# A change to a kernel

A Trainium2 kernel in raw Bass. Each change is traced through the code before it is run; then its result is given, and at the end why.

## The inputs

From the reference program:

~~~python
kernel_name = 'mk_early_fusion_d1_tok_img768_r4_1ec06c'
~~~

The reference program's inputs, by name, type and shape:

~~~text
x: float32 [32, 3, 224, 224]
txt: float32 [32, 77, 192]
L0_tok_W: float32 [192, 768]
L0_tok_b: float32 [192]
L0_attn_qkv_w: float32 [576, 192]
L0_attn_proj_w: float32 [192, 192]
L0_attn_proj_b: float32 [192]
L0_attn_rpe_w: float32 [16, 8]
L0_ffn_w1: float32 [512, 192, 16]
L0_ffn_w2: float32 [192, 512, 16]
~~~

## The kernel

This version passes the check below. Parts that the changes do not touch are left out, as marked.

~~~python
from contextlib import ExitStack
import numpy as np
import concourse.bass as bass
from concourse import mybir
F32 = mybir.dt.float32
F16 = mybir.dt.float16
I32 = mybir.dt.int32
ALU = mybir.AluOpType
ACT = mybir.ActivationFunctionType
AX_X = mybir.AxisListType.X
P = 128
B = 32
N_IMG = 196
N_TXT = 77
N = N_IMG + N_TXT
C = 192
H = 12
D = C // H
HC = C // 2
KP = 6
GRID = int(N ** 0.5)
NG = GRID * GRID
SKIP = N - NG
TT = 91
NT = N // TT
HID = 512
HB = HID // P
NCP = 16
# ... lines 29 to 31 left out
NX = N + 4
GW = 2 * N
ATT_TILES = 27
S_BUF = 3
E_BUF = 4
SLOTS = (12, 16, 16)
NSLOT = sum(SLOTS)
N_CONST = 16 * 10
SLOT0 = (0, 12, 28)
MAGIC = 1.5 * 2.0 ** 23
H_KNOT = 8.0 / 13.0
XSCALE = 1.0 / (4.0 * H_KNOT)
XBIAS = (4.0 / H_KNOT + 3.0) / 4.0 - 0.5
XLO, XHI = -0.5, 19.0 / 4.0 - 0.5
EPS = 1e-5
VS = 8192.0
EXP_BITS = 0x7F800000
QSCALE = D ** -0.5
N_CD, N_CA = 21, 9
W1_PIECE, W2_PIECE = 4, 8
N_PIECE = 24 // W1_PIECE + NCP * HB // W2_PIECE
N_WEXP = 6
N_LN = 9
N_FIX = 3 * 24 + 3
def att_tile(u):
    g, r = divmod(u, 9)
    return (4 * g + r // 2, r % 2) if r < 8 else (g, None)
def fixes_before(u):
    g, r = divmod(u, 9)
    return g * 25 + 3 * r
JOBS = ([("tok", t) for t in range(NT)] + [("yT", t) for t in range(NT)] + [("qk", j) for j in range(4)]
        + [("v", t) for t in range(NT)] + [("oT", t) for t in range(3)] + [("proj", t) for t in range(NT)]
        + [("zT", t) for t in range(NT)])
JOB = {job: j for j, job in enumerate(JOBS)}
EVAC_BY = {"tok": "dve", "yT": "act", "qk": "act", "v": "act", "oT": "act", "proj": "dve", "zT": "act"}
def evac_engine(job):
    if job[0] == "qk" and job[1] >= 2:
        return "dve"
    return EVAC_BY[job[0]]
def evac_count(j):
    e = evac_engine(JOBS[j])
    return e, sum(evac_engine(x) == e for x in JOBS[:j + 1])
N_EVAC = {e: sum(evac_engine(x) == e for x in JOBS) for e in ("act", "dve")}
def plan_front():
    s = [(("tok", t), 2.0) for t in range(NT)] + [(("ln", 0), 5.0)]
    s += [(("yT", t), 0.7) for t in range(NT)] + [(("qk", j), 1.0) for j in range(4)]
    s += [(("v", t), 0.7) for t in range(NT)]
    for u in range(ATT_TILES + 2):
        if u < ATT_TILES:
            s.append((("scores", u), 0.8))
        if 1 <= u <= ATT_TILES:
            s.append((("pT", u - 1), 0.4))
        if u >= 2:
            s.append((("pv", u - 2), 0.8))
    s.append((("norm", 0), 3.0))
    s += [(("oT", t), 0.5) for t in range(3)] + [(("proj", t), 0.7) for t in range(NT)]
    s += [(("ln", 1), 5.0)] + [(("zT", t), 0.5) for t in range(NT)]
    return s
def plan_prep(g):
    order = ["d0", "d1", "d2", "a0", "a1", "a2", "a3", "d3", "d4", "a4", "d5", "d6", "d7", "d8", "d9",
             "d10", "d11", "d12", "a5", "d13", "a6", "d14", "d15", "a7", "d16", "a8", "d17", "d18", "d19", "d20"]
    return [(("prep", g, o), 0.4) for o in order]
def plan_back():
    s = plan_prep(0)
    s += [(("slot", 0, k), 2.7) for k in range(SLOTS[0])]
    s += [(("hidden", b), 0.5) for b in range(HB)] + plan_prep(1)
    for k in range(SLOTS[1]):
        s.append((("slot", 1, k), 1.15))
        if k == 2:
            s += plan_prep(2)
    s += [(("slot", 2, k), 1.15) for k in range(SLOTS[2])]
    s += [(("ffn_out", 0), 0.5)] + [(("res", t), 0.5) for t in range(NT)]
    return s
def merge(front, back):
    tf, tb = sum(w for _, w in front), sum(w for _, w in back)
    keyed, at = [], 0.0
    for n, (s, w) in enumerate(front):
        keyed.append((at / tf, 1, n, s, "f"))
        at += w
    at = 0.0
    for n, (s, w) in enumerate(back):
        keyed.append((at / tb, 0, n, s, "b"))
        at += w
    return [(side, s) for _, _, _, s, side in sorted(keyed, key=lambda k: k[:3])]
def plan_body(has_front, has_back):
    f = plan_front() if has_front else []
    b = plan_back() if has_back else []
    m = merge(f, b)
    return m + ([("f", ("keep", 0))] if has_front else [])
def build(nc, xT, txt, tok_w, tok_b, wqkv, wproj, proj_b, rpe, w1, w2, ident_in, mask_in, small_in, sel_in, out):
    with ExitStack() as ctx:
        def sb(name, shape, dt=F32):
            return ctx.enter_context(nc.sbuf_tensor(name, shape, dt))
        def sem(name):
            return ctx.enter_context(nc.semaphore(name))
# ... lines 127 to 138 left out
        small = sb("small", [P, 8])
        x_sb = sb("x_sb", [P, KP, N_IMG])
        h_sb = sb("h_sb", [TT, NT, C])
# ... lines 142 to 146 left out
        yT = sb("yT", [HC, 2, N])
# ... lines 148 to 152 left out
        pT = sb("pT_sb", [TT, 2, 3 * P])
# ... lines 154 to 158 left out
        oT = yT
        x1 = sb("x1", [P, GW])
        x2 = sb("x2", [P, HB, N])
        vtmp = sb("vtmp", [P, 4, GW])
        val = sb("val", [P, 2, 4, 2, GW], F16)
        idx = sb("idx", [P, 2, 4, GW], F16)
# ... lines 165 to 168 left out
        g_ = sb("g_", [P, GW])
        ta = sb("ta", [P, GW])
        ty = sb("ty", [P, GW])
        mask = sb("mask", [P, 2, GW], F16)
        basis = sb("basis", [P, E_BUF, 2, GW], F16)
        yf = sb("yf", [P, 2, N])
        o_sb = sb("o_sb", [TT, NT, C])
        pf = [ctx.enter_context(nc.psum_tensor(f"pf{b}", [P, 512], F32)) for b in range(HB)]
        ps = [ctx.enter_context(nc.psum_tensor(f"ps{b}", [P, 512], F32)) for b in range(2)]
        pt = ctx.enter_context(nc.psum_tensor("pt", [P, 512], F32))
        po = ctx.enter_context(nc.psum_tensor("po", [P, 512], F32))
# ... lines 180 to 189 left out
        s_wlo = sem("s_wlo")
# ... lines 191 to 193 left out
        s_txt = sem("s_txt")
# ... lines 195 to 198 left out
        s_ln = sem("s_ln")
# ... lines 200 to 203 left out
        s_keep = sem("s_keep")
# ... lines 205 to 215 left out
        s_cd = sem("s_cd")
        s_ca = sem("s_ca")
        s_basis = sem("s_basis")
# ... lines 219 to 221 left out
        s_rT = sem("s_rT")
        s_res = sem("s_res")
        def wait(eng, s, value):
            if isinstance(value, int) and value <= 0:
                return
            eng.wait_ge(s, value)
        def first(img):
            return isinstance(img, int) and img == 0
        def apart(eng):
            eng.nop(nofuse=True)
        def wait_job(eng, img, j):
            e, n = evac_count(j)
            wait(eng, s_evac[e], img * N_EVAC[e] + n)
# ... lines 235 to 243 left out
        def stage(n, src):
            flat = val[:, n % 2, :, :, :].rearrange("p a b c -> p (a b c)").bitcast(F32)
            a, b = src.shape[1:]
            return flat[:, 0:a * b].rearrange("p (a b) -> p a b", a=a)
        def cols(t):
            return slice(TT * t, TT * t + TT)
        block = ctx.enter_context(nc.Block())
        def run(eng, do_front, do_back, between=None):
            def body(i, has_front, has_back):
                for side, step in plan_body(has_front, has_back):
                    if side == "f":
                        do_front(i, step)
                    else:
                        do_back(i - 1, step)
            body(0, True, False)
            if between:
                between()
            body(1, True, True)
            with eng.Fori(2, B) as i:
                body(i, True, True)
            body(B, False, True)
        @block.sync
        def _(eng):
            for dst, src in ((tokw_sb, tok_w), (tokb_sb, tok_b), (wqkv_sb, wqkv), (wproj_sb, wproj),
                             (projb_sb, proj_b), (rpe_sb, rpe), (ident, ident_in), (masks, mask_in), (small, small_in),
                             (sel, sel_in)):
                dst_ap = dst[tuple(slice(None) for _ in dst.shape)]
                eng.dma_start(dst_ap, src).then_inc(s_const, 16)
            def load(i):
                eng.dma_start(x_sb[:, :, :], xT[i]).then_inc(s_x, 16)
            def load_txt(i):
                eng.dma_start(h_sb[TT - N_TXT:TT, 2, :], txt[i]).then_inc(s_txt, 16)
            load(0)
            load_txt(0)
            eng.dma_start(w1_32[:, :, :], w1).then_inc(s_wffn, 16)
            eng.dma_start(w2_32[:, :, :], w2).then_inc(s_wffn, 16)
            def body(i, has_next, has_back):
                if has_next:
                    eng.wait_ge(s_job, (i - 1) * len(JOBS) + NT)
                    load(i)
                    eng.wait_ge(s_keep, i)
                    load_txt(i)
                if has_back:
                    eng.wait_ge(s_res, (i - 1) * NT)
                    eng.dma_start(out[i - 2].rearrange("(t p) c -> p t c", p=TT), o_sb[:, :, :]).then_inc(s_out, 16)
            body(1, True, False)
            with eng.Fori(2, B) as i:
                body(i, True, True)
            body(B, False, True)
            body(B + 1, False, True)
            eng.wait_ge(s_out, 16 * B)
        @block.tensor
        def _(eng):
# ... lines 297 to 411 left out
            def back(i, step):
                kind = step[0]
                if kind == "slot":
                    _, g, k = step
                    n = SLOT0[g] + k
                    eng.wait_ge(s_basis, i * NSLOT + n + 1)
                    e = basis[:, n % E_BUF, :, :]
                    if g == 0 and k == 0:
                        wait(eng, s_ffn, i * 2)
                        wait(eng, s_res, i * NT)
                    if g == 1 and k == 0:
                        eng.wait_ge(s_hid, i * HB + 2)
                    for half in range(2):
                        hi, lo = (e[:, x, N * half:N * half + N] for x in range(2))
                        if g == 0:
                            c = 2 * k + half
                            for b in range(HB):
                                w_hi = w1_16[:, c, P * b:P * b + P]
                                w_lo = w1_16[:, c, HID + P * b:HID + P * b + P]
                                products = ((w_hi, hi), (w_hi, lo), (w_lo, hi))
                                for n_, (w, x) in enumerate(products):
                                    mm = nc.tensor.matmul(pf[b][:, 0:N], w, x, start=(c == 0 and n_ == 0),
                                                          stop=(c == 23 and n_ == 2))
                        else:
                            c = k * HB + 2 * (g - 1) + half
                            start, stop = g == 1 and k == 0 and half == 0, g == 2 and k == 15 and half == 1
                            w_hi, w_lo, w_both = (w2_16[:, c, P * x:P * x + P] for x in range(3))
                            products = ((0, w_hi, hi, start, False), (0, w_hi, lo, False, False),
                                        (0, w_lo, hi, False, stop), (1, w_both, hi, start, False),
                                        (1, w_both, lo, False, stop))
                            for m, w, x, first_mm, last_mm in products:
                                mm = nc.tensor.matmul(pf[m][:, 0:N], w, x, start=first_mm, stop=last_mm)
                    mm.then_inc(s_slot, 1)
                elif kind == "res":
                    t = step[1]
                    eng.wait_ge(s_ffn, i * 2 + 2)
                    eng.wait_ge(s_hid, i * HB + HB)
                    if t == 2:
                        eng.wait_ge(s_res, i * NT + 1)
                    dst = pf[2 + t % 2]
                    nc.tensor.matmul(dst[0:TT, 0:P], yf[:, 0, cols(t)], ident[:, :], start=True, stop=True)
                    mm = nc.tensor.matmul(dst[0:TT, P:C], yf[:, 1, cols(t)], sel[:, :], start=True, stop=True)
                    mm.then_inc(s_rT, 1)
            eng.wait_ge(s_const, N_CONST)
            run(eng, front, back, lambda: eng.wait_ge(s_wlo, N_PIECE))
        @block.scalar
        def _(eng):
            act = nc.scalar.activation
            def front(i, step):
# ... lines 461 to 474 left out
                elif kind == "oT":
# ... lines 476 to 478 left out
                    else:
                        act(oT[:, :, 0:SKIP], src[0:HC, 0:2 * P].rearrange("p (c n) -> p c n", c=2)[:, :, 0:SKIP],
                            ACT.Copy).then_inc(s_evac["act"], 1)
                elif kind == "zT":
                    if t == 0:
                        wait(eng, s_cd, (i - 1) * 3 * N_CD + 3)
                    act(x1[:, :].rearrange("p (c n) -> p c n", c=2)[:, :, cols(t)],
                        src[:, 0:2 * TT].rearrange("p (c n) -> p c n", c=2), ACT.Copy,
                        bias=XBIAS, scale=XSCALE).then_inc(s_evac["act"], 1)
                elif kind == "scores":
                    u = t
# ... lines 490 to 494 left out
                elif kind == "pT":
                    u = t
                    eng.wait_ge(s_ptr, i * ATT_TILES + u + 1)
                    if u >= 2:
                        eng.wait_ge(s_pv, i * ATT_TILES + u - 1)
                    act(pT[:, u % 2, :], pt[0:TT, 0:3 * P], ACT.Copy).then_inc(s_ptc, 1)
            def back(i, step):
                kind = step[0]
                if kind == "prep" and step[2][0] == "a":
                    g, o = step[1], int(step[2][1:])
                    base_d, base_a = (i * 3 + g) * N_CD, (i * 3 + g) * N_CA
                    s0, e1, e0, s1 = (vtmp[:, m, :] for m in range(4))
                    if o == 0:
                        eng.wait_ge(s_cd, base_d + 3)
                        act(ta[:, :], g_[:, :], ACT.Abs, scale=4.0).then_inc(s_ca, 1)
                    elif o == 1:
                        eng.wait_ge(s_ca, base_a + 1)
                        act(e0, ta[:, :], ACT.Copy, scale=-VS, bias=VS).then_inc(s_ca, 1)
                    elif o == 2:
                        act(s0, ta[:, :], ACT.Square, scale=-1.0, bias=1.0).then_inc(s_ca, 1)
                    elif o == 3:
                        act(ty[:, :], ta[:, :], ACT.Abs, scale=-1.0, bias=1.0).then_inc(s_ca, 1)
                    elif o == 4:
                        eng.wait_ge(s_cd, base_d + 5)
                        act(s1, e1, ACT.Square, scale=4.0).then_inc(s_ca, 1)
                    else:
                        m, d_op = ((0, 13), (2, 14), (3, 16), (1, 17))[o - 5]
                        eng.wait_ge(s_cd, base_d + d_op)
                        act(val[:, g % 2, m, 0, :], vtmp[:, m, :], ACT.Copy).then_inc(s_ca, 1)
                elif kind == "hidden":
                    b = step[1]
                    if b == 0:
                        eng.wait_ge(s_slot, i * NSLOT + SLOTS[0])
                        eng.wait_ge(s_cd, i * 3 * N_CD + 3)
                    act(x2[:, b, :], pf[b][:, 0:N], ACT.Identity, scale=wback[:, 0:1],
                        bias=small[:, 7:8]).then_inc(s_hid, 1)
                elif kind == "ffn_out":
                    eng.wait_ge(s_slot, (i + 1) * NSLOT)
                    wait(eng, s_rT, i * NT)
                    for m in range(2):
                        act(yf[:, m, :], pf[m][:, 0:N], ACT.Copy, scale=wback[:, 1:2]).then_inc(s_ffn, 1)
# ... lines 536 to 546 left out
            run(eng, front, back)
        @block.vector
        def _(eng):
            ve = nc.vector
            def front(i, step):
# ... lines 552 to 561 left out
                elif kind == "ln":
# ... lines 563 to 570 left out
                    for m in range(NT):
                        eng.wait_ge(s_ln, base + m + 1)
                        apart(eng)
                        ve.bn_aggr(mv[:, m, :], stats[:, m, :]).then_inc(s_ln, 1)
                    eng.wait_ge(s_rstd, i * 2 + t + 1)
                    if t == 1:
                        wait_job(eng, i, JOB[("yT", NT - 1)])
                    else:
                        if not first(i):
# ... lines 580 to 628 left out
                elif kind == "proj":
                    if t == 0:
                        eng.wait_ge(s_hb, i + 1)
                    ve.tensor_tensor(h_sb[:, t, :], src[0:TT, 0:C], h_sb[:, t, :], ALU.add).then_inc(s_evac["dve"], 1)
            def back(i, step):
                kind = step[0]
                if kind == "prep" and step[2][0] == "d":
# ... lines 636 to 639 left out
                    V = [vtmp[:, m, :] for m in range(4)]
                    s0, e1, e0, s1 = V
                    I = [idx[:, st, m, :] for m in range(4)]
                    ts, stt, tt = ve.tensor_scalar, ve.scalar_tensor_tensor, ve.tensor_tensor
                    if o == 0:
                        if g == 0:
                            wait_job(eng, i, JOB[("zT", NT - 1)])
                        else:
                            eng.wait_ge(s_hid, i * HB + 2 * g)
                        op = ts(x4, x4, XLO, XHI, ALU.max, ALU.min)
                    elif o == 1:
                        eng.wait_ge(s_cd, d + 1)
                        op = ts(I[0], x4, MAGIC, MAGIC, ALU.add, ALU.subtract)
                    elif o == 2:
                        eng.wait_ge(s_cd, d + 2)
                        op = tt(g_[:, :], x4, I[0], ALU.subtract)
                    elif o == 3:
                        eng.wait_ge(s_cd, d + 3)
                        op = ts(e1, g_[:, :], -0.25, 0.25, ALU.max, ALU.min)
                    elif o == 4:
                        eng.wait_ge(s_cd, d + 4)
                        op = stt(e1, e1, 2.0, g_[:, :], ALU.mult, ALU.subtract)
                    elif o in (5, 6, 7):
                        m = o - 4
                        op = stt(I[m], g_[:, :], 0.25 * m - 0.5, I[0], ALU.is_ge, ALU.add)
                    elif o == 8:
                        eng.wait_ge(s_ca, a + 4)
                        op = stt(ty[:, :], ty[:, :], -1.5, s0, ALU.add, ALU.mult)
                    elif o == 9:
                        op = stt(e0, s0, -3.0, e0, ALU.add, ALU.mult)
                    elif o == 10:
                        eng.wait_ge(s_cd, d + 9)
                        op = ts(ta[:, :], ty[:, :], -2.0 * VS, VS, ALU.mult, ALU.add)
                    elif o == 11:
                        op = ts(ty[:, :], ty[:, :], 2.0 * VS, 2.0 * VS, ALU.mult, ALU.add)
                    elif o == 12:
                        eng.wait_ge(s_cd, d + 11)
                        op = tt(V[0], ta[:, :], e0, ALU.subtract)
                    elif o == 13:
                        op = tt(V[2], ta[:, :], e0, ALU.add)
                    elif o == 14:
                        eng.wait_ge(s_ca, a + 5)
                        op = stt(e1, s1, -3.0, e1, ALU.add, ALU.mult)
                    elif o == 15:
                        eng.wait_ge(s_cd, d + 15)
                        op = stt(V[3], e1, 4.0 * VS, ty[:, :], ALU.mult, ALU.add)
                    elif o == 16:
                        op = stt(V[1], e1, -4.0 * VS, ty[:, :], ALU.mult, ALU.add)
                    else:
                        m = (0, 2, 3, 1)[o - 17]
                        eng.wait_ge(s_ca, a + 6 + o - 17)
                        op = tt(val[:, st, m, 1, :], V[m], val[:, st, m, 0, :], ALU.subtract)
                    op.then_inc(s_cd, 1)
                elif kind == "slot":
                    _, g, k = step
                    n = SLOT0[g] + k
                    st = g % 2
                    if k == 0:
                        eng.wait_ge(s_cd, (i * 3 + g + 1) * N_CD)
                    wait(eng, s_slot, i * NSLOT + n - E_BUF + 1)
                    e = basis[:, n % E_BUF, :, :]
                    mk = mask[:, n % 2, :]
                    parts = []
                    if g == 0:
                        for half in range(2):
                            c = 2 * k + half
                            if c < NCP:
                                m, scal, x0 = c % 4, float(c // 4 + (c % 4 > 0)), 0
                            else:
                                m, x0 = (c - NCP) % 4, N
                                base = 2 * ((c - NCP) // 4) + (m > 0)
                                scal = small[:, base:base + 1]
                            parts.append((slice(N * half, N * half + N), slice(x0, x0 + N), m, scal))
                    else:
                        m = k % 4
                        parts.append((slice(0, GW), slice(0, GW), m, float(k // 4 + (m > 0))))
# ... lines 716 to 762 left out
            run(eng, front, back)
        @block.gpsimd
        def _(eng):
            gp = nc.gpsimd
            def front(i, step):
                kind, t = step
                if kind == "ln":
                    base = (i * 2 + t) * N_LN
                    eng.wait_ge(s_ln, base + 6)
                    apart(eng)
                    gp.tensor_scalar(rstd[:, :], mv[:, :, 1], EPS, 1.0, ALU.add, ALU.mult).then_inc(s_var, 1)
                    eng.wait_ge(s_var, i * 2 + t + 1)
                    gp.tensor_tensor(rstd[:, :], rstd[:, :], small[0:TT, 6:7].broadcast_to([TT, NT]),
                                     ALU.pow).then_inc(s_rstd, 1)
                    if t == 0:
                        eng.wait_ge(s_ln, base + 9)
                        gp.tensor_tensor(h_sb[:, :, :], h_sb[:, :, :],
                                         projb_sb[:, :].unsqueeze(1).broadcast_to([TT, NT, C]),
                                         ALU.add).then_inc(s_hb, 1)
                    else:
                        for m in range(NT):
                            eng.wait_ge(s_ln, base + 6 + m + 1)
                            apart(eng)
                            gp.tensor_copy(z[:, m, C:256], z[:, m, P:C]).then_inc(s_dup, 1)
                elif kind == "keep":
                    wait(eng, s_res, i * NT)
                    apart(eng)
                    gp.tensor_copy(hres[:, :, :], h_sb[:, :, :]).then_inc(s_keep, 1)
            def back(i, step):
                pass
            eng.wait_ge(s_wmax, 2)
            gp.partition_all_reduce(wmax[:, 2:4], wmax[:, 0:2], P, bass.bass_isa.ReduceOp.max).then_inc(s_wall, 1)
            eng.wait_ge(s_const, N_CONST)
            run(eng, front, back)
def _bucket():
    alpha, beta, gamma = 1.9, 3.8, 15.2
    co = np.stack(np.meshgrid(np.arange(GRID), np.arange(GRID), indexing="ij"), -1).reshape(-1, 2).astype(np.float64)
    dis = np.round(np.sqrt(((co[:, None] - co[None]) ** 2).sum(-1)))
    far = np.minimum(np.round(alpha + np.log(np.maximum(dis, 1e-9) / alpha) / np.log(gamma / alpha) * (beta - alpha)),
                     beta).astype(np.int64)
    return np.where(dis <= alpha, np.round(dis).astype(np.int64), far)
def _constants():
# ... lines 805 to 808 left out
        for m, w, at in ((1, W1, 0), (2, W2, W1)):
# ... lines 810 to 812 left out
    small = np.zeros((P, 8), np.float32)
    for n in range(4):
        small[:64, n], small[64:, n] = n, n + 1
# ... lines 816 to 819 left out
    sel = np.tile(np.eye(64, dtype=np.float32), (2, 1))
    return np.eye(P, dtype=np.float32), masks, small, sel
def kernel(x, txt, L0_tok_W, L0_tok_b, L0_attn_qkv_w, L0_attn_proj_w, L0_attn_proj_b, L0_attn_rpe_w, L0_ffn_w1,
# ... lines 823 to 826 left out
    x, txt, tw, tb, qkv, pw, pb, rw, w1, w2 = (np.asarray(a) for a in (
        x, txt, L0_tok_W, L0_tok_b, L0_attn_qkv_w, L0_attn_proj_w, L0_attn_proj_b, L0_attn_rpe_w, L0_ffn_w1,
        L0_ffn_w2))
# ... lines 830 to 836 left out
    ident, masks, small, sel = _constants()
    arrays = {
# ... lines 839 to 841 left out
        "rpe": c(np.tile(rw, (HC // D, 1))), "w1": c(w1l), "w2": c(w2l), "ident_in": ident, "mask_in": masks,
# ... lines 843 to 845 left out
    args = [nc.dram_tensor(n, v.shape, mybir.dt.from_np(v.dtype), kind="ExternalInput").ap() for n, v in arrays.items()]
    out = nc.dram_tensor("out", (B, N, C), F32, kind="ExternalOutput").ap()
# ... lines 848 to 851 left out
~~~

## The check

Each version is built for the chip and then run in the instruction-level simulator with its race detector on. The run must end, and the outputs must be finite and agree with the reference within bounds. A version can fail by a data race, a semaphore race, a deadlock, NaN or inf, wrong values, a read of memory that it has not written, or a refusal by the build. The simulator fills memory that was never written with NaN and refuses most reads of bytes that still belong to an earlier tile. The race detector takes semaphore waits and drains, with what follows from them, as order. Queue order serves between TensorE's matmuls and transposes, except in the row-tile case below; on another engine it does not order a compute instruction's write after an earlier compute instruction's read, whatever the distance. It also counts as data races, when nothing orders them, two engines on one PSUM bank and 32-partition quadrant, reads included; two matmuls from different row tiles of one tiling mode into one bank and quadrant; and two Pool instructions in which different Q7 cores both read or both write the same 16 partitions, the cores being counted from each operand's start partition. A wait on an engine's compute instruction covers its earlier compute instructions. Most reads of SBUF or PSUM bytes last written under another tensor's name are refused, padding included.

## Change 1, to the kernel above

~~~diff
--- before.py
+++ after.py
@@ -32,13 +32,14 @@
 NX = N + 4
 GW = 2 * N
 ATT_TILES = 27
+HOP = 0.2
 S_BUF = 3
 E_BUF = 4
 SLOTS = (12, 16, 16)
 NSLOT = sum(SLOTS)
 N_CONST = 16 * 10
 SLOT0 = (0, 12, 28)
-MAGIC = 1.5 * 2.0 ** 23
+IDX0 = 1536.0
 H_KNOT = 8.0 / 13.0
 XSCALE = 1.0 / (4.0 * H_KNOT)
 XBIAS = (4.0 / H_KNOT + 3.0) / 4.0 - 0.5
@@ -47,7 +48,7 @@
 VS = 8192.0
 EXP_BITS = 0x7F800000
 QSCALE = D ** -0.5
-N_CD, N_CA = 21, 9
+N_CD, N_CA, N_CP = 11, 15, 4
 W1_PIECE, W2_PIECE = 4, 8
 N_PIECE = 24 // W1_PIECE + NCP * HB // W2_PIECE
 N_WEXP = 6
@@ -72,52 +73,144 @@
     e = evac_engine(JOBS[j])
     return e, sum(evac_engine(x) == e for x in JOBS[:j + 1])
 N_EVAC = {e: sum(evac_engine(x) == e for x in JOBS) for e in ("act", "dve")}
-def plan_front():
-    s = [(("tok", t), 2.0) for t in range(NT)] + [(("ln", 0), 5.0)]
-    s += [(("yT", t), 0.7) for t in range(NT)] + [(("qk", j), 1.0) for j in range(4)]
-    s += [(("v", t), 0.7) for t in range(NT)]
-    for u in range(ATT_TILES + 2):
-        if u < ATT_TILES:
-            s.append((("scores", u), 0.8))
-        if 1 <= u <= ATT_TILES:
-            s.append((("pT", u - 1), 0.4))
-        if u >= 2:
-            s.append((("pv", u - 2), 0.8))
-    s.append((("norm", 0), 3.0))
-    s += [(("oT", t), 0.5) for t in range(3)] + [(("proj", t), 0.7) for t in range(NT)]
-    s += [(("ln", 1), 5.0)] + [(("zT", t), 0.5) for t in range(NT)]
-    return s
-def plan_prep(g):
-    order = ["d0", "d1", "d2", "a0", "a1", "a2", "a3", "d3", "d4", "a4", "d5", "d6", "d7", "d8", "d9",
-             "d10", "d11", "d12", "a5", "d13", "a6", "d14", "d15", "a7", "d16", "a8", "d17", "d18", "d19", "d20"]
-    return [(("prep", g, o), 0.4) for o in order]
-def plan_back():
-    s = plan_prep(0)
-    s += [(("slot", 0, k), 2.7) for k in range(SLOTS[0])]
-    s += [(("hidden", b), 0.5) for b in range(HB)] + plan_prep(1)
-    for k in range(SLOTS[1]):
-        s.append((("slot", 1, k), 1.15))
-        if k == 2:
-            s += plan_prep(2)
-    s += [(("slot", 2, k), 1.15) for k in range(SLOTS[2])]
-    s += [(("ffn_out", 0), 0.5)] + [(("res", t), 0.5) for t in range(NT)]
-    return s
-def merge(front, back):
-    tf, tb = sum(w for _, w in front), sum(w for _, w in back)
-    keyed, at = [], 0.0
-    for n, (s, w) in enumerate(front):
-        keyed.append((at / tf, 1, n, s, "f"))
-        at += w
-    at = 0.0
-    for n, (s, w) in enumerate(back):
-        keyed.append((at / tb, 0, n, s, "b"))
-        at += w
-    return [(side, s) for _, _, _, s, side in sorted(keyed, key=lambda k: k[:3])]
+PREP = {
+    "d0": [], "a0": ["d0"], "d1": ["a0"], "a1": ["d0"], "a2": ["d0"], "a3": ["d0"], "a4": ["d1"],
+    "a5": ["a4"], "a6": ["a4"], "a7": ["a4"], "d2": ["d1"], "d3": ["d2"], "a8": ["d3"],
+    "d4": ["a7"], "d5": ["a5", "a6"], "a9": ["d4"], "d6": ["a9", "d5"], "d7": ["d6"], "a10": ["d4"],
+    "d8": ["a8"], "d9": ["d8", "a10"], "d10": ["d9"], "a11": ["d6"], "a12": ["d7"], "a13": ["d9"], "a14": ["d10"],
+    "p0": ["a11"], "p1": ["a12"], "p2": ["a13"], "p3": ["a14"],
+}
+PREP_US = {"d0": 0.35, "d2": 0.35}
+def tasks(has_front, has_back):
+    t = {}
+    def add(eng, step, us, *needs):
+        t[eng, step] = (us, [n for n in needs if n is not None])
+    if has_front:
+        def job(step, us, evac_us, *needs):
+            j = JOB[step]
+            before = JOBS[j - 3] if j >= 3 else None
+            add("pe", step, us, before and (evac_engine(before), before), *needs)
+            add(evac_engine(step), step, evac_us, ("pe", step))
+        for n in range(NT):
+            job(("tok", n), 1.9, 0.35)
+        for n in range(2):
+            src = "tok" if n == 0 else "proj"
+            add("dve", ("ln", n), 2.0, *[("dve", (src, m)) for m in range(NT)])
+            add("pool", ("ln", n), 1.2, ("dve", ("ln", n)))
+            add("dve", ("lnb", n), 0.9, ("pool", ("ln", n)), ("pe", ("yT", NT - 1)) if n else None)
+            add("pool", ("lnb", n), 1.5, ("dve", ("lnb", n)))
+        for n in range(NT):
+            job(("yT", n), 0.3, 0.3, ("dve", ("lnb", 0)))
+        y = ("act", ("yT", NT - 1))
+        for n in range(4):
+            job(("qk", n), 0.95, 0.8, y)
+        for n in range(NT):
+            job(("v", n), 0.7, 0.35, y)
+        qkv = [(evac_engine(x), x) for x in JOBS[JOB["qk", 0]:JOB["v", NT - 1] + 1]]
+        for u in range(ATT_TILES):
+            skip = att_tile(u)[1] is None
+            add("pe", ("scores", u), 1.9 if skip else 0.5, *(qkv if u == 0 else []),
+                ("act", ("scores", u - 2)) if u >= 2 else None)
+            add("dve", ("scores", u), 0.8 if skip else 1.45, ("pe", ("scores", u)))
+            add("act", ("scores", u), 0.5, ("dve", ("scores", u)), ("pe", ("pT", u - S_BUF)) if u >= S_BUF else None)
+            add("pe", ("pT", u), 0.5, ("act", ("scores", u)), ("act", ("pT", u - 1)) if u else None)
+            add("act", ("pT", u), 0.5, ("pe", ("pT", u)), ("pe", ("pv", u - 2)) if u >= 2 else None)
+            add("pe", ("pv", u), 1.2 if skip else 0.75, ("act", ("pT", u)),
+                ("dve", ("pv", u - 1)) if u and u % 9 == 0 else None)
+            if u % 9 == 8:
+                add("dve", ("pv", u), 0.2, ("pe", ("pv", u)))
+        last = ATT_TILES - 1
+        add("dve", ("norm", 0), 1.3, ("dve", ("pv", last)))
+        for n in range(3):
+            job(("oT", n), 0.4, 0.4, ("dve", ("norm", 0)))
+        for n in range(NT):
+            job(("proj", n), 0.7, 0.35, *[("act", ("oT", m)) for m in range(3)], ("pool", ("lnb", 0)))
+        for n in range(NT):
+            job(("zT", n), 0.3, 0.4, ("dve", ("lnb", 1)), ("pool", ("lnb", 1)))
+            if has_back:
+                e, x = "act", ("zT", n)
+                t[e, x][1].extend([("dve", ("prep", 0, "d1")), ("act", ("prep", 0, "a3"))])
+        add("pool", ("keep", 0), 2.1, *[("dve", ("proj", n)) for n in range(NT)],
+            *([("dve", ("res", n)) for n in range(NT)] if has_back else []))
+    if has_back:
+        name = {"d": "dve", "a": "act", "p": "pool"}
+        for g in range(3):
+            for o, needs in PREP.items():
+                e = name[o[0]]
+                first = []
+                if o == "d0" and g:
+                    first = [("act", ("hidden", b)) for b in range(2 * g)]
+                if o == "a0" and g == 2:
+                    first = [("dve", ("slot", 0, SLOTS[0] - 1))]
+                if o == "a4" and g:
+                    first = [("pool", ("prep", g - 1, f"p{m}")) for m in range(4)]
+                add(e, ("prep", g, o), {"d": PREP_US.get(o, 0.65), "a": 0.65, "p": 1.2}[o[0]], *first,
+                    *[(name[x[0]], ("prep", g, x)) for x in needs])
+            for k in range(SLOTS[g]):
+                n = SLOT0[g] + k
+                gp = next(((h, n - E_BUF - SLOT0[h]) for h in (2, 1, 0) if n - E_BUF >= SLOT0[h]), None)
+                ready = [(name[x[0]], ("prep", g, x)) for x in ("p0", "p1", "p2", "p3", "a1", "a2", "a3")] if k == 0 else []
+                add("dve", ("slot", g, k), 0.95 if g == 0 else 0.85, ("pe", ("slot", *gp)) if gp else None,
+                    ("dve", ("slot", g, k - 1)) if k else None, *ready)
+                add("pe", ("slot", g, k), 2.75 if g == 0 else 1.15, ("dve", ("slot", g, k)),
+                    ("act", ("hidden", 1)) if g == 1 and k == 0 else None)
+        for b in range(HB):
+            add("act", ("hidden", b), 0.45, ("pe", ("slot", 0, SLOTS[0] - 1)), ("act", ("hidden", b - 1)) if b else None)
+        add("act", ("ffn_out", 0), 0.8, ("pe", ("slot", 2, SLOTS[2] - 1)), ("act", ("hidden", HB - 1)))
+        for n in range(NT):
+            add("pe", ("res", n), 0.9, ("act", ("ffn_out", 0)), ("dve", ("res", n - 2)) if n >= 2 else None)
+            add("dve", ("res", n), 0.35, ("pe", ("res", n)))
+    return t
 def plan_body(has_front, has_back):
-    f = plan_front() if has_front else []
-    b = plan_back() if has_back else []
-    m = merge(f, b)
-    return m + ([("f", ("keep", 0))] if has_front else [])
+    t = tasks(has_front, has_back)
+    follows = {k: [] for k in t}
+    for k, (_, needs) in t.items():
+        for n in needs:
+            follows[n].append(k)
+    rest = {}
+    def way(k):
+        if k not in rest:
+            rest[k] = t[k][0] + HOP + max((way(f) for f in follows[k]), default=0.0)
+        return rest[k]
+    for k in t:
+        way(k)
+    seq = {k: n for n, k in enumerate(t)}
+    chains = {}
+    for k in t:
+        e, step = k
+        kind = (e, step[0]) if step[0] not in ("prep", "slot") else (e, step[0])
+        if step[0] == "prep" or (e != "pe" and step in JOB):
+            kind = (e, "job" if step in JOB else "prep")
+        chains.setdefault(kind, []).append(k)
+    for (e, kind), ks in chains.items():
+        if kind == "job":
+            ks.sort(key=lambda k: JOB[k[1]])
+        elif kind == "prep":
+            ks.sort(key=lambda k: (k[1][1], int(k[1][2][1:])))
+    pe_jobs = sorted((k for k in t if k[0] == "pe" and k[1] in JOB), key=lambda k: JOB[k[1]])
+    if pe_jobs:
+        chains["pe", "jobs"] = pe_jobs
+    before = {k: list(needs) for k, (_, needs) in t.items()}
+    for ks in chains.values():
+        for a, b in zip(ks, ks[1:]):
+            before[b].append(a)
+    end, order = {}, []
+    free = {e: 0.0 for e in ("pe", "dve", "act", "pool")}
+    left = set(t)
+    while left:
+        best = None
+        for k in left:
+            if all(n in end for n in before[k]):
+                at = max([free[k[0]]] + [end[n] + (HOP if n[0] != k[0] else 0.0) for n in before[k]])
+                key = (at, -rest[k], seq[k])
+                if best is None or key < best[0]:
+                    best = (key, k)
+        (at, _, _), k = best
+        end[k] = free[k[0]] = at + t[k][0]
+        order.append((at, k))
+        left.discard(k)
+    order.sort(key=lambda x: x[0])
+    return [k for _, k in order], max(end.values())
 def build(nc, xT, txt, tok_w, tok_b, wqkv, wproj, proj_b, rpe, w1, w2, ident_in, mask_in, small_in, sel_in, out):
     with ExitStack() as ctx:
         def sb(name, shape, dt=F32):
@@ -172,6 +265,7 @@
         mask = sb("mask", [P, 2, GW], F16)
         basis = sb("basis", [P, E_BUF, 2, GW], F16)
         yf = sb("yf", [P, 2, N])
+        te = yf[:, :, :].rearrange("p a b -> p (a b)")
         o_sb = sb("o_sb", [TT, NT, C])
         pf = [ctx.enter_context(nc.psum_tensor(f"pf{b}", [P, 512], F32)) for b in range(HB)]
         ps = [ctx.enter_context(nc.psum_tensor(f"ps{b}", [P, 512], F32)) for b in range(2)]
@@ -215,6 +309,7 @@
         s_on = sem("s_on")
         s_cd = sem("s_cd")
         s_ca = sem("s_ca")
+        s_cp = sem("s_cp")
         s_basis = sem("s_basis")
         s_slot = sem("s_slot")
         s_hid = sem("s_hid")
@@ -247,14 +342,15 @@
             return flat[:, 0:a * b].rearrange("p (a b) -> p a b", a=a)
         def cols(t):
             return slice(TT * t, TT * t + TT)
+        plans = {which: plan_body(*which)[0] for which in ((True, False), (True, True), (False, True))}
         block = ctx.enter_context(nc.Block())
-        def run(eng, do_front, do_back, between=None):
+        def run(me, eng, do_front, do_back, between=None):
             def body(i, has_front, has_back):
-                for side, step in plan_body(has_front, has_back):
-                    if side == "f":
+                for name, step in plans[has_front, has_back]:
+                    if name == me and step[0] in ("prep", "slot", "hidden", "ffn_out", "res"):
+                        do_back(i - 1, step)
+                    elif name == me:
                         do_front(i, step)
-                    else:
-                        do_back(i - 1, step)
             body(0, True, False)
             if between:
                 between()
@@ -282,6 +378,7 @@
                     eng.wait_ge(s_job, (i - 1) * len(JOBS) + NT)
                     load(i)
                     eng.wait_ge(s_keep, i)
+                    eng.wait_ge(s_ln, i * 2 * N_LN)
                     load_txt(i)
                 if has_back:
                     eng.wait_ge(s_res, (i - 1) * NT)
@@ -453,7 +550,7 @@
                     mm = nc.tensor.matmul(dst[0:TT, P:C], yf[:, 1, cols(t)], sel[:, :], start=True, stop=True)
                     mm.then_inc(s_rT, 1)
             eng.wait_ge(s_const, N_CONST)
-            run(eng, front, back, lambda: eng.wait_ge(s_wlo, N_PIECE))
+            run("pe", eng, front, back, lambda: eng.wait_ge(s_wlo, N_PIECE))
         @block.scalar
         def _(eng):
             act = nc.scalar.activation
@@ -481,7 +578,7 @@
                             ACT.Copy).then_inc(s_evac["act"], 1)
                 elif kind == "zT":
                     if t == 0:
-                        wait(eng, s_cd, (i - 1) * 3 * N_CD + 3)
+                        wait(eng, s_cd, (i - 1) * 3 * N_CD + 2)
                     act(x1[:, :].rearrange("p (c n) -> p c n", c=2)[:, :, cols(t)],
                         src[:, 0:2 * TT].rearrange("p (c n) -> p c n", c=2), ACT.Copy,
                         bias=XBIAS, scale=XSCALE).then_inc(s_evac["act"], 1)
@@ -500,32 +597,46 @@
                     act(pT[:, u % 2, :], pt[0:TT, 0:3 * P], ACT.Copy).then_inc(s_ptc, 1)
             def back(i, step):
                 kind = step[0]
-                if kind == "prep" and step[2][0] == "a":
+                if kind == "prep":
                     g, o = step[1], int(step[2][1:])
-                    base_d, base_a = (i * 3 + g) * N_CD, (i * 3 + g) * N_CA
+                    d, a, p = (i * 3 + g) * N_CD, (i * 3 + g) * N_CA, (i * 3 + g) * N_CP
                     s0, e1, e0, s1 = (vtmp[:, m, :] for m in range(4))
-                    if o == 0:
-                        eng.wait_ge(s_cd, base_d + 3)
+                    x4 = x1[:, :] if g == 0 else x2[:, 2 * (g - 1):2 * g, :].rearrange("p a b -> p (a b)")
+                    if o <= 3:
+                        eng.wait_ge(s_cd, d + 1)
+                        act(idx[:, g % 2, o, :], x4, ACT.Copy, bias=IDX0 - 0.25 * o).then_inc(s_ca, 1)
+                    elif o == 4:
+                        eng.wait_ge(s_cd, d + 2)
+                        wait(eng, s_cp, p)
                         act(ta[:, :], g_[:, :], ACT.Abs, scale=4.0).then_inc(s_ca, 1)
-                    elif o == 1:
-                        eng.wait_ge(s_ca, base_a + 1)
-                        act(e0, ta[:, :], ACT.Copy, scale=-VS, bias=VS).then_inc(s_ca, 1)
-                    elif o == 2:
-                        act(s0, ta[:, :], ACT.Square, scale=-1.0, bias=1.0).then_inc(s_ca, 1)
-                    elif o == 3:
-                        act(ty[:, :], ta[:, :], ACT.Abs, scale=-1.0, bias=1.0).then_inc(s_ca, 1)
-                    elif o == 4:
-                        eng.wait_ge(s_cd, base_d + 5)
+                    elif o in (5, 6, 7):
+                        eng.wait_ge(s_ca, a + 5)
+                        if o == 5:
+                            act(e0, ta[:, :], ACT.Copy, scale=-VS, bias=VS).then_inc(s_ca, 1)
+                        elif o == 6:
+                            act(s0, ta[:, :], ACT.Square, scale=-1.0, bias=1.0).then_inc(s_ca, 1)
+                        else:
+                            act(ty[:, :], ta[:, :], ACT.Abs, scale=-1.0, bias=1.0).then_inc(s_ca, 1)
+                    elif o == 8:
+                        eng.wait_ge(s_cd, d + 4)
                         act(s1, e1, ACT.Square, scale=4.0).then_inc(s_ca, 1)
+                    elif o == 9:
+                        eng.wait_ge(s_cd, d + 5)
+                        act(ta[:, :], ty[:, :], ACT.Copy, scale=-2.0 * VS, bias=VS).then_inc(s_ca, 1)
+                    elif o == 10:
+                        eng.wait_ge(s_cd, d + 5)
+                        if g == 0:
+                            wait(eng, s_rT, i * NT)
+                        act(te[:, :], ty[:, :], ACT.Copy, scale=2.0 * VS, bias=2.0 * VS).then_inc(s_ca, 1)
                     else:
-                        m, d_op = ((0, 13), (2, 14), (3, 16), (1, 17))[o - 5]
-                        eng.wait_ge(s_cd, base_d + d_op)
+                        m, d_op = ((0, 7), (2, 8), (3, 10), (1, 11))[o - 11]
+                        eng.wait_ge(s_cd, d + d_op)
                         act(val[:, g % 2, m, 0, :], vtmp[:, m, :], ACT.Copy).then_inc(s_ca, 1)
                 elif kind == "hidden":
                     b = step[1]
                     if b == 0:
                         eng.wait_ge(s_slot, i * NSLOT + SLOTS[0])
-                        eng.wait_ge(s_cd, i * 3 * N_CD + 3)
+                        eng.wait_ge(s_cd, i * 3 * N_CD + 2)
                     act(x2[:, b, :], pf[b][:, 0:N], ACT.Identity, scale=wback[:, 0:1],
                         bias=small[:, 7:8]).then_inc(s_hid, 1)
                 elif kind == "ffn_out":
@@ -544,7 +655,7 @@
                 for part, hi, _ in parts:
                     op = act(hi, st[:, :, part], ACT.Copy)
                 op.then_inc(s_whi, 1)
-            run(eng, front, back)
+            run("act", eng, front, back)
         @block.vector
         def _(eng):
             ve = nc.vector
@@ -572,6 +683,7 @@
                         eng.wait_ge(s_ln, base + m + 1)
                         apart(eng)
                         ve.bn_aggr(mv[:, m, :], stats[:, m, :]).then_inc(s_ln, 1)
+                elif kind == "lnb":
                     eng.wait_ge(s_rstd, i * 2 + t + 1)
                     if t == 1:
                         wait_job(eng, i, JOB[("yT", NT - 1)])
@@ -632,14 +744,13 @@
                     ve.tensor_tensor(h_sb[:, t, :], src[0:TT, 0:C], h_sb[:, t, :], ALU.add).then_inc(s_evac["dve"], 1)
             def back(i, step):
                 kind = step[0]
-                if kind == "prep" and step[2][0] == "d":
+                if kind == "prep":
                     g, o = step[1], int(step[2][1:])
                     d, a = (i * 3 + g) * N_CD, (i * 3 + g) * N_CA
                     st = g % 2
                     x4 = x1[:, :] if g == 0 else x2[:, 2 * (g - 1):2 * g, :].rearrange("p a b -> p (a b)")
                     V = [vtmp[:, m, :] for m in range(4)]
                     s0, e1, e0, s1 = V
-                    I = [idx[:, st, m, :] for m in range(4)]
                     ts, stt, tt = ve.tensor_scalar, ve.scalar_tensor_tensor, ve.tensor_tensor
                     if o == 0:
                         if g == 0:
@@ -648,54 +759,43 @@
                             eng.wait_ge(s_hid, i * HB + 2 * g)
                         op = ts(x4, x4, XLO, XHI, ALU.max, ALU.min)
                     elif o == 1:
-                        eng.wait_ge(s_cd, d + 1)
-                        op = ts(I[0], x4, MAGIC, MAGIC, ALU.add, ALU.subtract)
+                        eng.wait_ge(s_ca, a + 1)
+                        op = stt(g_[:, :], idx[:, st, 0, :], -IDX0, x4, ALU.add, ALU.subtract)
                     elif o == 2:
                         eng.wait_ge(s_cd, d + 2)
-                        op = tt(g_[:, :], x4, I[0], ALU.subtract)
+                        wait(eng, s_cp, (i * 3 + g) * N_CP)
+                        op = ts(e1, g_[:, :], -0.25, 0.25, ALU.max, ALU.min)
                     elif o == 3:
                         eng.wait_ge(s_cd, d + 3)
-                        op = ts(e1, g_[:, :], -0.25, 0.25, ALU.max, ALU.min)
+                        op = stt(e1, e1, 2.0, g_[:, :], ALU.mult, ALU.subtract)
                     elif o == 4:
-                        eng.wait_ge(s_cd, d + 4)
-                        op = stt(e1, e1, 2.0, g_[:, :], ALU.mult, ALU.subtract)
-                    elif o in (5, 6, 7):
-                        m = o - 4
-                        op = stt(I[m], g_[:, :], 0.25 * m - 0.5, I[0], ALU.is_ge, ALU.add)
+                        eng.wait_ge(s_ca, a + 8)
+                        op = stt(ty[:, :], ty[:, :], -1.5, s0, ALU.add, ALU.mult)
+                    elif o == 5:
+                        op = stt(e0, s0, -3.0, e0, ALU.add, ALU.mult)
+                    elif o == 6:
+                        eng.wait_ge(s_ca, a + 10)
+                        eng.wait_ge(s_cd, d + 6)
+                        op = tt(V[0], ta[:, :], e0, ALU.subtract)
+                    elif o == 7:
+                        op = tt(V[2], ta[:, :], e0, ALU.add)
                     elif o == 8:
-                        eng.wait_ge(s_ca, a + 4)
-                        op = stt(ty[:, :], ty[:, :], -1.5, s0, ALU.add, ALU.mult)
+                        eng.wait_ge(s_ca, a + 9)
+                        op = stt(e1, s1, -3.0, e1, ALU.add, ALU.mult)
                     elif o == 9:
-                        op = stt(e0, s0, -3.0, e0, ALU.add, ALU.mult)
+                        eng.wait_ge(s_ca, a + 11)
+                        eng.wait_ge(s_cd, d + 9)
+                        op = stt(V[3], e1, -4.0 * VS, te[:, :], ALU.mult, ALU.add)
                     elif o == 10:
-                        eng.wait_ge(s_cd, d + 9)
-                        op = ts(ta[:, :], ty[:, :], -2.0 * VS, VS, ALU.mult, ALU.add)
-                    elif o == 11:
-                        op = ts(ty[:, :], ty[:, :], 2.0 * VS, 2.0 * VS, ALU.mult, ALU.add)
-                    elif o == 12:
-                        eng.wait_ge(s_cd, d + 11)
-                        op = tt(V[0], ta[:, :], e0, ALU.subtract)
-                    elif o == 13:
-                        op = tt(V[2], ta[:, :], e0, ALU.add)
-                    elif o == 14:
-                        eng.wait_ge(s_ca, a + 5)
-                        op = stt(e1, s1, -3.0, e1, ALU.add, ALU.mult)
-                    elif o == 15:
-                        eng.wait_ge(s_cd, d + 15)
-                        op = stt(V[3], e1, 4.0 * VS, ty[:, :], ALU.mult, ALU.add)
-                    elif o == 16:
-                        op = stt(V[1], e1, -4.0 * VS, ty[:, :], ALU.mult, ALU.add)
-                    else:
-                        m = (0, 2, 3, 1)[o - 17]
-                        eng.wait_ge(s_ca, a + 6 + o - 17)
-                        op = tt(val[:, st, m, 1, :], V[m], val[:, st, m, 0, :], ALU.subtract)
+                        op = stt(V[1], e1, 4.0 * VS, te[:, :], ALU.mult, ALU.add)
                     op.then_inc(s_cd, 1)
                 elif kind == "slot":
                     _, g, k = step
                     n = SLOT0[g] + k
                     st = g % 2
                     if k == 0:
-                        eng.wait_ge(s_cd, (i * 3 + g + 1) * N_CD)
+                        eng.wait_ge(s_ca, (i * 3 + g + 1) * N_CA)
+                        eng.wait_ge(s_cp, (i * 3 + g + 1) * N_CP)
                     wait(eng, s_slot, i * NSLOT + n - E_BUF + 1)
                     e = basis[:, n % E_BUF, :, :]
                     mk = mask[:, n % 2, :]
@@ -704,15 +804,15 @@
                         for half in range(2):
                             c = 2 * k + half
                             if c < NCP:
-                                m, scal, x0 = c % 4, float(c // 4 + (c % 4 > 0)), 0
+                                m, scal, x0 = c % 4, IDX0 + c // 4, 0
                             else:
                                 m, x0 = (c - NCP) % 4, N
-                                base = 2 * ((c - NCP) // 4) + (m > 0)
+                                base = (c - NCP) // 4
                                 scal = small[:, base:base + 1]
                             parts.append((slice(N * half, N * half + N), slice(x0, x0 + N), m, scal))
                     else:
                         m = k % 4
-                        parts.append((slice(0, GW), slice(0, GW), m, float(k // 4 + (m > 0))))
+                        parts.append((slice(0, GW), slice(0, GW), m, IDX0 + k // 4))
                     for to, at, m, scal in parts:
                         op = ve.tensor_scalar(mk[:, to], idx[:, st, m, at], scal, None, ALU.is_equal)
                     op.then_inc(s_mask, 1)
@@ -760,7 +860,7 @@
                                           ALU.subtract)
                     op.then_inc(s_ones, 1)
             ve.memset(v[:, :, :, D], 1.0).then_inc(s_ones, 1)
-            run(eng, front, back)
+            run("dve", eng, front, back)
         @block.gpsimd
         def _(eng):
             gp = nc.gpsimd
@@ -774,6 +874,8 @@
                     eng.wait_ge(s_var, i * 2 + t + 1)
                     gp.tensor_tensor(rstd[:, :], rstd[:, :], small[0:TT, 6:7].broadcast_to([TT, NT]),
                                      ALU.pow).then_inc(s_rstd, 1)
+                elif kind == "lnb":
+                    base = (i * 2 + t) * N_LN
                     if t == 0:
                         eng.wait_ge(s_ln, base + 9)
                         gp.tensor_tensor(h_sb[:, :, :], h_sb[:, :, :],
@@ -785,15 +887,20 @@
                             apart(eng)
                             gp.tensor_copy(z[:, m, C:256], z[:, m, P:C]).then_inc(s_dup, 1)
                 elif kind == "keep":
+                    wait_job(eng, i, JOB[("proj", NT - 1)])
                     wait(eng, s_res, i * NT)
                     apart(eng)
                     gp.tensor_copy(hres[:, :, :], h_sb[:, :, :]).then_inc(s_keep, 1)
             def back(i, step):
-                pass
+                _, g, o = step
+                m = (0, 2, 3, 1)[int(o[1:])]
+                eng.wait_ge(s_ca, (i * 3 + g) * N_CA + 12 + int(o[1:]))
+                gp.tensor_tensor(val[:, g % 2, m, 1, :], vtmp[:, m, :], val[:, g % 2, m, 0, :],
+                                 ALU.subtract).then_inc(s_cp, 1)
             eng.wait_ge(s_wmax, 2)
             gp.partition_all_reduce(wmax[:, 2:4], wmax[:, 0:2], P, bass.bass_isa.ReduceOp.max).then_inc(s_wall, 1)
             eng.wait_ge(s_const, N_CONST)
-            run(eng, front, back)
+            run("pool", eng, front, back)
 def _bucket():
     alpha, beta, gamma = 1.9, 3.8, 15.2
     co = np.stack(np.meshgrid(np.arange(GRID), np.arange(GRID), indexing="ij"), -1).reshape(-1, 2).astype(np.float64)
@@ -811,8 +918,8 @@
             masks[:, t, at:at + w] = rows[:, j0:j0 + w] == m
             assert (rows == m).sum() == masks[:, t, at:at + w].sum()
     small = np.zeros((P, 8), np.float32)
-    for n in range(4):
-        small[:64, n], small[64:, n] = n, n + 1
+    for n in range(2):
+        small[:64, n], small[64:, n] = IDX0 + 2 * n, IDX0 + 2 * n + 1
     par = (np.arange(P) // D) % 2
     small[:, 4], small[:, 5] = QSCALE * (par == 0), QSCALE * (par == 1)
     small[:, 6] = -0.5
~~~

### Trace

1. Hunks in order.
 - Constants: `MAGIC` becomes `IDX0 = 1536.0`; `HOP` is new; `N_CD, N_CA, N_CP = 11, 15, 4`.
 - Planner: a dependency table and a list scheduler replace the merged order; each engine's order may change.
 - `te` views `yf` as [P, 546]; `s_cp` is new.
 - `run` takes an engine name.
 - Sync: `load_txt` also waits `s_ln >= i * 2 * N_LN`.
 - Scalar: prep a0..a14, writing `idx`, `ta`, `e0`, `s0`, `ty`, `s1`, `te`, `val` hi.
 - Vector: prep d0..d10; `ln` splits into `ln` and `lnb`; slot waits and comparison scalars change.
 - Pool: `lnb`, `keep` with a job wait, and `val` lo subtractions.
 - `_constants`: the columns of `small` become `IDX0 + 2n` and `IDX0 + 2n + 1`.

2. Index arithmetic. `act(idx[...], x4, ACT.Copy, bias=IDX0 - 0.25 * o)` writes F16. Between 1024 and 2048 the fp16 spacing is 1, so the write rounds to an integer. x4 is clipped to [-0.5, 4.25], so o=0 gives 1536 + round(x4). The old I[m] was I0 + (g >= 0.25m - 0.5) with g = x4 - I0, compared with c//4 + 1 for m > 0. The new I[m] is round(x4 - 0.25m), compared with c//4. For m=1: g >= -0.25 gives old I0+1; new round(I0 + g - 0.25) is I0 for g > -0.25 and I0-1 below it. The shift by one matches. The fp32 sum 1536 + x loses bits below 2^-13, which can move a point only near a boundary. There the basis value is at a knot, with nearly zero weight by continuity. For g near ±0.5, d1 uses the same I0, so g stays consistent with it, within 2^-13.

3. Sign. `stt(g_, idx, -IDX0, x4, ADD, SUBTRACT)` gives I0 - x4 = -g. a4 takes Abs(4g), which is even. d2 clips, d3 gives 2*clip(-g) - (-g) = -old e1. a8 squares it. d8: (s1 - 3)*e1, which is odd, so negated. d9 uses -4VS for V[3] where +4VS stood, and d10 +4VS for V[1]. Consistent.

4. Small columns. Group 0 half 2 has `base = (c - NCP)//4`, c = 16..23, so base 0 or 1; columns 0 and 1 are filled with 1536+2n low and 1536+2n+1 high. Old m=0: base 0 or 2, values n = 0, 2 and n+1. Same after the shift. Columns 2 and 3 go unused in the printed lines. F16 holds 1536..1541 exactly, and scalars are fp32.

5. Count of s_cd per prep. d0→1, d1→2, d2→3, d3→4, d4→5, d5→6, d6→7, d7→8, d8→9, d9→10, d10→11. The chain sort by (g, o) fixes this order per engine. Waits: a0 d+1; a4 d+2; a8 d+4; a9 and a10 d+5; a11 d+7 (V0 by d6), a12 d+8 (V2 by d7), a13 d+10 (V3 by d9), a14 d+11 (V1 by d10). All match. s_ca: a0→1, a4→5, a5→6, a6→7, a7→8, a8→9, a9→10, a10→11, a11..a14→12..15. d1 waits a+1, d4 a+8, d6 a+10, d8 a+9, d9 a+11. Pool waits a+12+o for a11+o. All match.

6. Hazards on buffers within a prep. d4 writes `ty`, read by d4 itself and produced by a7 (a+8). d5 reads s0 and e0 after a+8 covers a5 and a6. d5 writes e0 after d4; d4 reads s0, no conflict. d6 reads e0 behind `s_cd, d + 6` and `ta` behind a+10. d6 writes V[0] = s0, which d4 and d5 read; d+6 covers both. d7 writes V[2] = e0 in place, which d6 reads as its input. Is a write after an earlier read on the Vector engine ordered? The check says queue order on another engine does not order a write after an earlier read.

 V = [vtmp m 0..3] and `s0, e1, e0, s1 = V`, so e0 is V[2]. d6 reads V[2] and d7 writes V[2], with no wait on d+7 between. The old code had the same pair: o==12 read e0 and o==13 wrote V[2], with no wait at 13. That version passes with the same two operations back to back. So either the detector tolerates an in-place streaming write on this engine or there is something else; the pair itself is unchanged. Same for old o==8/o==9 (e0) and o==15 (reads e1, writes V[3]) then o==16 (writes V[1] = e1). New d9 and d10 are that pair again. Since the unchanged pairs pass, an in-place element-aligned pair on Vector is not what separates the versions.

7. Other pairs in the new code. d8 writes e1 in place; a8 read e1, and a+9 covers it. d9 writes s1 = V[3], which d8 reads: `s_cd, d + 9`. d3 in place after d+3. d2 writes e1 = V[1]: earlier readers are a14 and Pool p3 of the previous prep; `wait(s_cp, (i*3+g)*N_CP)` covers p3, which waits a14. d2 reads g_ written by d1: d+2. d1 writes g_: earlier readers are d2 and d3 of the previous prep on Vector itself and a4. d1 waits `a + 1` of this prep; a0 waited `d + 1`, so d0 and all earlier Vector instructions are complete; a4 of the previous prep precedes a0 on Scalar and is covered by the s_ca wait. Closed.

8. Scalar write-after-read. a9 writes `ta`, which a5, a6 and a7 read: a9 waits d+5, d4 waited a+8. Closed. a4 writes `ta`; earlier readers d6 and d7 of the previous prep: s_cp at p covers p1, which waited a12, which waited d+8. Closed. a7 writes `ty`: previous readers a9, a10 on Scalar, and d4/d5; a10's completion was awaited by d9 (a+11), a13 waited d9, p2 waited a13, a4 waited p. Closed. a5 and a6 write e0 and s0, previously read by a11, a12, p0, p1: closed by s_cp. a8 writes s1, read by a13 and p2: closed by a4's wait. a10 writes `te`, read by previous d9 and d10: p3 ← a14 ← d+11. Closed.

9. `te` aliases `yf`. ffn_out writes yf at the end of the back image; res matmuls read it. Group 0's a10 waits `s_rT >= i * NT`, so all earlier res reads finish. For groups 1 and 2 the same holds. ffn_out then writes yf after d10 of group 2; it waits `s_slot >= (i+1)*NSLOT`, which rests on slots that waited s_cp. Same tensor name. Closed.

10. idx and val across groups. idx[st] for g=2 shares st=0 with g=0, read by slot(0, ·) masks. a0 of g=2 waits `d + 1` of g=2. d0 of g=2 waits s_hid >= i*4+4; hidden b=0 waits s_slot = 12, so all group 0 slots have run on the PE, whose s_basis implies the masks. For image i+1, g=0, a0 writes idx[0], last read by slots of group 2 at image i. a0 waits only d0 of the next image, s_cd. Vector runs slots of image i before d0? Within one body, prep 0 belongs to the image whose front ran in the previous body, and everything of back(i-1) precedes the next body on Vector. d0's completion covers earlier Vector instructions. Closed. g=1 against the previous image's g=1: the same. val[0] at g=2 against the basis multiplication of group 0: a11 comes later still. Closed.

11. x1. d0 clips x1 in place; a0..a3 and d1 read it; next writer is zT at t==0 waiting `(i - 1) * 3 * N_CD + 2`, covering d1 of back image i-1. The readers a0..a3 are on Scalar itself, as is zT. Is a zT write after a1, a2, a3's reads ordered? d1 waits only a+1, so s_cd = 2 proves a0 complete, not a1..a3. The plan puts zT after prep a3 in Scalar issue order, but queue order on an engine other than TensorE does not order a write after an earlier read. What lies between? a4 has no wait on s_ca; a5 waits a+5, which covers a1..a3, if a5 precedes zT. Plan: zT needs lnb 1 and thus norm and the whole attention chain (27 tiles), near the body's end, while prep 0 starts at time 0. So a5 of g=0, and much more, comes well before zT(0) on Scalar. Closed by `eng.wait_ge(s_ca, a + 5)`.

12. x2. d0 of g in place; a0..a3 read x2; hidden(b) of the next image writes it. hidden waits `i*3*N_CD + 2`, which with Scalar's own later waits covers it. Closed.

13. Front splits and deadlock. The schedule is one global order respecting `before`; the real waits must all be implied. Vector `lnb` waits s_rstd from Pool `ln`; Pool `lnb` t=0 waits base+9, from Vector lnb. The order in Pool is kept through chains ("pool","ln"), ("pool","lnb"); ln 1 follows lnb 0 through proj. Chain kinds "ln" and "lnb" are separate but dependent. Slots and prep: mask double-buffer waits are Vector-internal or unseen.
 d0 of g=1 needs hidden 0,1; Vector waits s_hid. Planned. Pool preps for g=1 against `keep` with wait on `s_res >= i*NT`: keep of body i needs res of back i-1, planned. p steps of g=0,1,2 come in chain order.
 a4 g=1 waits s_cp of g=0: planned. d2 waits s_cp: a4 precedes d2? d2 needs only d1; p of g-1 is needed by a4, not d2. Could d2 of g=1 be put on Vector ahead of something that the p's of g=0 need? slot(0,0) needs p0..p3 of g=0 and hidden needs the slots of group 0, so d0 of g=1 already follows. g=2's d0 needs hidden 3, while g=1's p's may lag: p's of g=1 need d3..d10 of g=1, earlier in the Vector prep chain, with a's in chain order. Closed.
 a10 at g=0 waits s_rT of the previous body: closed. slot(0,0) on PE waits `s_res >= i*NT`, earlier body.

14. load_txt. It writes h_sb rows for tile 2 and waits s_keep >= i and s_ln >= i*18. s_ln of 18 per image means both lnb parts are done; sync's wait follows front(i-1). Pool's keep needs proj via `wait_job`. The keep copy reads h_sb; lnb 1 on Vector reads h_sb. Both covered. Does `keep` previously sit behind an s_ln wait covering proj? Now `wait_job(JOB[("proj", NT-1)])`. hres rows read by res of image i-1: s_res. Closed.

 Vector's left-out tok job writes h_sb of image i+1 after keep of image i? The old plan placed keep last on Pool and Vector's `tok` write must have had its own wait; that front part is left out. Its needs are not visible.

15. Reordered sharing of PSUM and `s_evac`. pf[2], pf[3] take res outputs, guarded by s_hid and s_res. Front jobs use left-out banks; their waits remain by job number, kept in JOB order by the chains. Semaphore increments with two sources: s_cp by Pool only, s_ca by Scalar only. s_evac is per engine. Closed.

16. Pool legality. `gp.tensor_tensor` reads F32 vtmp and F16 val and writes F16 in SBUF: no PSUM, start partition 0 for all. Full [128, 546] on same-core partitions. Two Pool instructions writing different m: same core, no clash. `small[0:TT, 6:7]` unchanged. te reshape of a contiguous yf is legal.

17. Weight staging. `stage` uses `val` as F32 scratch before `run`; the first val write (a11) comes after it in Scalar's program. Pool's own val write waits a11+, and Scalar's staging reads come earlier in program order. Stage reads by Vector (low parts) are covered by d6 reaching s_cd (`d + 7`). The name is the same. Closed.

18. Weighing. No printed line fails. The riskiest new access is `te` over `yf`, closed by `wait(eng, s_rT, i * NT)`, and zT over x1, closed by a5's wait. The remaining exposure is left-out front code under a changed engine order: waits that leaned on the old order of slots against attention tiles cannot be seen. The forecast is a pass with that reservation.

Verdict before the run: it passes the check (chance of passing: 66 in 100).

### Result

The version passed the check.

## Why change 1 passed

A near version failed with a data race:

~~~text
RaceCondition: Single-core race (core 0)
WRITE(h_sb) without proper synchronization with prior op READ(h_sb) which is DVE instruction #170, but this WRITE is only synchronized with DVE instructions through #167. The current op is SDMA packets on HWDGE queue of SP (qSPDynamicHW) engines 0,1,2,3,4,5,6,7,8,9,10 (#15 on engine 0).
Prior Instruction I-5173 : DVE BNStats out=[dt.float32@stats_set+12:[[18, 91], [1, 6]]] in=[dt.float32@h_sb_set+384:[[576, 91], [1, 192]]]  update:S[s_ln]++1
[cut]
~~~

From that version to this one:

~~~diff
--- before.py
+++ after.py
@@ -379,4 +379,5 @@
                     load(i)
                     eng.wait_ge(s_keep, i)
+                    eng.wait_ge(s_ln, i * 2 * N_LN)
                     load_txt(i)
                 if has_back:
~~~

The weakest place is the text DMA that overwrites `h_sb[TT - N_TXT:TT, 2, :]` for the next image while the second layer norm of the current one still reads `h_sb`.

In the kernel before the change, Pool's `ln` step with `t == 1` waited `s_ln` at `base + 6` and then at `base + 6 + m + 1`, and `keep` came last in the body. So `s_keep` implied that Vector's statistics were complete.

The new planner gives `keep` only the `proj` evacuations and the `res` steps as needs. Pool may therefore run it before `ln` 1, behind `wait_job(eng, i, JOB[("proj", NT - 1)])`. Then `s_keep` orders the DMA after the projection adds and the earlier `res` steps, but not necessarily after `ln` 1's reads of `h_sb`.

`eng.wait_ge(s_ln, i * 2 * N_LN)` restores the order. `N_LN` is 9, so 18 increments per image cover both norms of images 0 to i - 1, `lnb` included.

The near version lacks exactly this line. Its message names the pair: an SP-queue write of `h_sb` against `DVE BNStats`, instruction #170, with order proved only through #167. That #167 is the last projection add is likely; the message does not say so.

The deciding rule, a DMA write must be ordered, by waits or drains and what follows from them, after every earlier compute instruction that reads those bytes, comes from the check and the message.

On a chip. No chip run of this version is shown, and a pass in the simulator leaves that open.

The trace in hindsight. Step 14 decided it: it read the added `s_ln` wait as covering `lnb` 1's reads of `h_sb`. It did not see that `keep` may now precede `ln` 1, which is why the line is needed; step 18 ranked `te` over `yf` as riskier.

Step 8 is false in "previous readers a9, a10 on Scalar, and d4/d5" of `ty`: d5 is `stt(e0, s0, -3.0, e0, ALU.add, ALU.mult)` and does not read `ty`; only d4 does. The conclusion stands.

Step 6 is false in "Same for old o==8/o==9 (e0)": old o==8 is `stt(ty[:, :], ty[:, :], -1.5, s0, ALU.add, ALU.mult)` and does not touch `e0`, so that is no such pair; the o==12/o==13 and o==15/o==16 pairs are real. Step 6 also rested on a guess about in-place pairs, step 11 on an uncomputed schedule, and steps 14, 15 and 17 partly on left-out lines. The pass settles these doubts for the checker.

To carry over. When a reordering lets a step that signals "buffer free" run earlier on its engine, list the waits that used to precede it in program order, and check that each reader those waits covered still reaches the DMA that overwrites the buffer.
